# A change to a kernel

A Trainium2 kernel in raw Bass. Each change is traced through the code before it is run; then its result is given, and at the end why.

## The inputs

From the reference program:

~~~python
kernel_name = 'mk_gnn_resnorm_d1_gnn_r8_b42399'
_drawn_inputs = setup_inputs
def setup_inputs(seed: int=0):
    np.random.seed(seed)
    _w = jnp.asarray
    def _rec_inputs():
        import jax
        import jax.numpy as jnp
        _gk = jax.random.key(seed)
        x = -0.000202 + 1 * jax.random.normal(jax.random.fold_in(_gk, 1), (12500, 128), jnp.float32)
        _s = jax.random.randint(jax.random.fold_in(_gk, 2), (200000,), 0, 12500, jnp.int32)
        _d = jax.random.randint(jax.random.fold_in(_gk, 3), (200000,), 0, 12500, jnp.int32)
        _loop = jnp.arange(12500, dtype=jnp.int32)
        src = jnp.concatenate([_s, _d, _loop])
        dst = jnp.concatenate([_d, _s, _loop])
        _o = jnp.argsort(dst, stable=True)
        src = src[_o]
        dst = dst[_o]
        return (x, src, dst)
    x, src, dst = _rec_inputs()
    def _L0_gnn_setup():
        import jax, jax.numpy as jnp
        import numpy as np
        N_NODES = 6250
        N_EDGES = 100000
        IN_FEAT = 128
        OUT_FEAT = 128
        key = jax.random.key(seed)
        ks = jax.random.split(key, 9)
        s = 1.0 / np.sqrt(IN_FEAT)
        return {'x': jax.random.normal(ks[0], (N_NODES, IN_FEAT), dtype=jnp.float32), 'src': jax.random.randint(ks[1], (N_EDGES,), 0, N_NODES), 'dst': jax.random.randint(ks[2], (N_EDGES,), 0, N_NODES), 'W1': jax.random.uniform(ks[3], (IN_FEAT, OUT_FEAT), jnp.float32, -s, s), 'b1': jax.random.uniform(ks[4], (OUT_FEAT,), jnp.float32, -s, s), 'W2': jax.random.uniform(ks[5], (OUT_FEAT, 1), jnp.float32, -s, s), 'b2': jax.random.uniform(ks[6], (1,), jnp.float32, -s, s), 'W4': jax.random.uniform(ks[7], (IN_FEAT, OUT_FEAT), jnp.float32, -s, s), 'b4': jax.random.uniform(ks[8], (OUT_FEAT,), jnp.float32, -s, s)}
    _L0_gnn_all = _L0_gnn_setup()
    _L0_gnn_in = {k: v for k, v in _L0_gnn_all.items() if k in ('W1', 'b1', 'W2', 'b2', 'W4', 'b4')}
    del _L0_gnn_all
    return {'x': x, 'src': src, 'dst': dst, 'L0_gnn_W1': _L0_gnn_in['W1'], 'L0_gnn_b1': _L0_gnn_in['b1'], 'L0_gnn_W2': _L0_gnn_in['W2'], 'L0_gnn_b2': _L0_gnn_in['b2'], 'L0_gnn_W4': _L0_gnn_in['W4'], 'L0_gnn_b4': _L0_gnn_in['b4']}
def setup_inputs(seed=0):
    import zlib
    import numpy as np
    out = dict(_drawn_inputs(seed))
    spreads = {}
    factors = {'L0_gnn_b1': 26.638}
    for name, (base, spread) in spreads.items():
        noise = np.random.default_rng([zlib.crc32(name.encode()), seed]).standard_normal(out[name].shape)
        drawn = base * np.exp(spread * noise) if base else spread * noise
        out[name] = jnp.asarray(drawn.astype(out[name].dtype))
    for name, factor in factors.items():
        out[name] = (out[name] * factor).astype(out[name].dtype)
    return out
~~~

## The kernel

This version passes the check below. Parts that the changes do not touch are left out, as marked.

~~~python
import concourse.bass as bass
from concourse import mybir
from contextlib import ExitStack
FP32 = mybir.dt.float32
BF16 = mybir.dt.bfloat16
I32 = mybir.dt.int32
ALU = mybir.AluOpType
ACT = mybir.ActivationFunctionType
AX = mybir.AxisListType
P = 128
F = 128
EPS = 1e-5
ROUND = 12582912.0
BT = 7
NB = 4
K = BT * NB
CHUNK = K * P
BATCH = BT * P
NEAR = 42
WK = 3 * NEAR
SW = F + 2
RB = 6
SB = 3
SLOTS = 4
DB = 2
HELD = 21
EARLY = 3
PACE = {10: 12, 13: 18, 16: 24}
PAIRS = (BT + 1) // 2
STEPS = 4
GT = 4
COLS = 8
BANKS = 6
STAGES = 4
GU = 4
ZR = 10
class Sizes:
    def __init__(self, nodes, edges):
# ... lines 39 to 49 left out
        self.last_base = nodes - P
        self.gp = max(n for n in range(1, P) if edges % (n * GU) == 0 and nodes % (n * GU) == 0)
        self.edge_turns = edges // (self.gp * GU)
        self.node_tiles = nodes // self.gp
# ... lines 54 to 56 left out
        self.held = [(h + 1) * self.batches // (HELD + 1) for h in range(HELD)]
        assert min(b - a for a, b in zip([0] + self.held, self.held)) > PAIRS * STEPS and self.groups > 16
class Chain:
    def __init__(self, eng, sem, before):
        self.eng, self.sem, self.count = eng, sem, before
    def __call__(self, ins):
        ins.then_inc(self.sem, 1)
        self.count = self.count + 1
        self.eng.wait_ge(self.sem, self.count)
def wait(eng, sem, value):
    if value > 0:
        eng.wait_ge(sem, value)
def build(nc, x, src, dst, W1, b1, W2, b2, W4, b4, x_cols, x_turned, src_tiles, dst_tiles, firsts, out):
    z = Sizes(x.shape[0], src.shape[0])
    with ExitStack() as ctx:
        def sb(name, shape, dt=FP32):
            return ctx.enter_context(nc.sbuf_tensor(name, shape, dt))
        def ps(name, shape, dt=FP32):
            return ctx.enter_context(nc.psum_tensor(name, shape, dt))
        def sem(name):
            return ctx.enter_context(nc.semaphore(name))
        def sems(name, n):
            return [sem(f"{name}{i}") for i in range(n)]
        acc = nc.dram_tensor("acc", (z.nodes + P, F + 1), FP32, kind="Internal").ap()
        table = nc.dram_tensor("table", (z.nodes, 2 * F), FP32, kind="Internal").ap()
        parts_of = nc.dram_tensor("parts_of", (SLOTS, 3 * P, F), BF16, kind="Internal").ap()
        w14 = sb("w14", [P, 2 * F])
        w2 = sb("w2", [P, 1])
        w2_rows = sb("w2_rows", [P, F])
        b1_col = sb("b1_col", [P, 1])
        b1_rows = sb("b1_rows", [P, F])
        b2_col = sb("b2_col", [P, 1])
        b4_rows = sb("b4_rows", [P, F])
        ones_col = sb("ones_col", [P, 1])
        ident = sb("ident", [P, P])
# ... lines 92 to 95 left out
        before = sb("before", [P, P])
# ... lines 97 to 114 left out
        hot_ne = sb("hot_ne", [P, 2, BATCH], BF16)
        hot_en = sb("hot_en", [P, SB, BT, P])
        diff = sb("diff", [P, BT, F])
        logit = sb("logit", [P, 2, BT])
        scaled_x = sb("scaled_x", [P, SB, BT, SW])
        window = sb("window", [P, 3, F])
        winT = sb("winT", [P, 2, P])
        lin = sb("lin", [P, 3, F])
        own = sb("own", [P, F])
        rest = sb("rest", [P, F])
        stage = sb("stage", [P, 2, 3, F], BF16)
        carry_sel = sb("carry_sel", [P, 2, P])
        sums = sb("sums", [P, SW])
        sw1 = sb("sw1", [P, 1])
        mix = sb("mix", [P, F])
# ... lines 130 to 142 left out
        def in_arena(n):
            lo = taken[0]
            taken[0] = lo + n
            assert taken[0] <= RB * BT * 2 * F
            return arena[:, lo:lo + n]
        dst_at = in_arena(z.tiles).bitcast(I32)
        first_i = in_arena(z.batches + 1).bitcast(I32)
# ... lines 150 to 154 left out
        g_src = in_arena(1).bitcast(I32)
        g_dst = in_arena(1).bitcast(I32)
        g_xs = in_arena(F)
        g_xd = in_arena(F)
        g_theta = in_arena(F)
        g_thetaT = in_arena(P)
        g_hidden = in_arena(P)
        g_wgt = in_arena(1)
        g_dst_f = in_arena(1)
        g_same = in_arena(P)
        g_earlier = in_arena(P)
        g_dup = in_arena(1)
        g_shift = in_arena(1)
        g_to_f = in_arena(1)
        g_to = in_arena(1).bitcast(I32)
        g_terms = in_arena(F + 1)
        g_rows = in_arena(F + 1)
        g_acc = in_arena(F + 1)
        g_x = in_arena(F)
        g_xT = in_arena(P)
        g_lin = in_arena(F)
        g_mix = in_arena(F)
        ps_z = [ps(f"ps_z{n}", [P, 2 * GT, F]) for n in range(2)]
        ps_sum = ps("ps_sum", [P, 512])
        ps_win = ps("ps_win", [P, 512])
        ps_log = ps("ps_log", [P, 512])
        ps_hid = ps("ps_hid", [P, 512])
        ps_col = ps_log[:, P:2 * P]
        ps_base = ps_log[:, 2 * P:2 * P + z.chunks]
        ps_near = ps_win[:, 0:z.batches + 1]
        ps_group = [ps_z[0][:, 0:GT, :], ps_z[0][:, GT:2 * GT, :], ps_z[1][:, 0:GT, :], ps_z[1][:, GT:2 * GT, :]] + [
            bank[:, :].rearrange("p (t f) -> p t f", f=F) for bank in (ps_hid, ps_sum)]
        ps_rel = [ps_z[n][:, 0:GT, :].rearrange("p t f -> p (t f)") for n in range(2)]
        def ps_wgt(g):
            lo = (g % 2) * BT
            return ps_log[:, lo:lo + tiles_of(g)]
        const_in = sem("const_in")
        w_in = sem("w_in")
        iota_done = sem("iota_done")
        const_chain = sem("const_chain")
        const_done = sem("const_done")
        src_in = sems("src_in", EARLY + 1)
        dst_in = sem("dst_in")
        first_in = sem("first_in")
        base_chain = sem("base_chain")
        base_ready = sem("base_ready")
        rel_ready = sem("rel_ready")
        group_in = sems("group_in", COLS)
        turned = sem("turned")
        turn_copied = sem("turn_copied")
        table_out = sems("table_out", STAGES)
        window_in = sems("window_in", 3)
        win_ready = sem("win_ready")
        own_ready = sem("own_ready")
        win_read = sem("win_read")
        high_ready = sem("high_ready")
        rest_ready = sem("rest_ready")
# ... lines 212 to 233 left out
        summed = sem("summed")
        sums_out = sem("sums_out")
        carry_ready = sem("carry_ready")
        rows_chain = sem("rows_chain")
# ... lines 238 to 258 left out
        (g_theta_ready, g_thetaT_ready, g_thetaT_copied, g_hid_ready, g_relu_ready, g_logit_ready,
         g_wgt_ready, g_terms_ready, g_dst_ready, g_spread, g_same_ready, g_to_ready, g_sum_ready,
         g_rows_ready, g_xT_ready, g_xT_copied, g_lin_ready, g_y_ready, g_chain, gn_chain) = [
            sem(name) for name in (
# ... lines 263 to 265 left out
                "g_xT_copied", "g_lin_ready", "g_y_ready", "g_chain", "gn_chain")]
        last_chunk = z.chunks - 1
        all_batches = z.batches + 1
        first_tiles = RB * BT
        def chunk_of(g):
            return min(g // NB, last_chunk)
        def chunk_and_place(g):
            return chunk_of(g), g - chunk_of(g) * NB
        def end_of(c):
            return all_batches if c == last_chunk else (c + 1) * NB
        def tiles_of(g):
            return z.tail_tiles if g == z.batches else BT
        held_no = {g: h for h, g in enumerate(z.held)}
        ringed = [g for g in range(all_batches) if g not in held_no]
        place = {g: n for n, g in enumerate(ringed)}
        def slot_of(g):
            return (place[g] % RB) * BT
        def landed(g):
            return 16 * (BT * (place[g] // RB) + tiles_of(g))
        def held_step(g):
            for h, at in enumerate(z.held):
                n = g - (z.held[h - 1] + 1 if h else 0)
                if g < at:
                    return (h, n // STEPS, n % STEPS) if 0 <= n < PAIRS * STEPS else None
            return None
        def pair(q):
            return range(2 * q, min(BT, 2 * q + 2))
        def wait_for_table(eng):
            for s in range(STAGES):
                eng.wait_ge(table_out[s], 16 * len(range(s, z.groups, STAGES)))
            eng.wait_ge(x_copied, 16 * z.groups)
        def by_chunk(a, k):
            return a[:, 0:z.chunks * k].rearrange("p (c k) -> p c k", k=k)
        def by_batch(a):
            return a[:, 0:z.chunks * K].rearrange("p (c k) -> p c k", k=BT)
        def spread_over(a, n, k):
            return a[:, 0:n].rearrange("p (c a) -> p c a", a=1).to_broadcast([P, n, k])
        def place_bases(dve):
            v = nc.vector
            link = Chain(dve, base_chain, 0)
            dve.wait_ge(first_in, 16)
            n, c = z.batches, z.chunks
            link(v.tensor_scalar(base_i[:, :], by_chunk(first_i, NB)[:, :, 0], z.last_base, None, ALU.min))
            v.tensor_tensor(by_chunk(near_off, NB), by_chunk(first_i, NB), spread_over(base_i, c, NB), ALU.subtract)
            link(v.tensor_tensor(near_off[:, n:n + 1], first_i[:, n:n + 1], base_i[:, c - 1:c], ALU.subtract))
            link(v.tensor_scalar(near_off[:, :], near_off[:, :], 0.0, float(P - NEAR), ALU.max, ALU.min))
            link(v.tensor_scalar(near_row[:, :], near_off[:, :], 3.0, None, ALU.mult))
            v.tensor_copy(base_f[:, :], base_i[:, :]).then_inc(base_ready, 1)
            dve.wait_ge(base_ready, 1)
            v.tensor_tensor(by_chunk(neg_ids, NB), by_chunk(near_off, NB), spread_over(base_f, c, NB), ALU.add)
            link(v.tensor_tensor(neg_ids[:, n:n + 1], near_off[:, n:n + 1], base_f[:, c - 1:c], ALU.add))
            v.tensor_scalar(neg_ids[:, :], neg_ids[:, :], node_no[:, :], -1.0, ALU.add, ALU.mult).then_inc(base_ready, 1)
            v.tensor_copy(ps_base, base_f[:, :]).then_inc(base_ready, 1)
            v.tensor_copy(ps_near, near_off[:, :]).then_inc(base_ready, 1)
            link(v.tensor_tensor(step[:, 1:c], base_f[:, 0:c - 1], base_f[:, 1:c], ALU.subtract))
        def place_rel(dve):
            v = nc.vector
            dve.wait_ge(dst_in, 16)
            dve.wait_ge(base_ready, 4)
            lo = z.chunks * K
            v.tensor_tensor(by_chunk(rel, K), by_chunk(dst_at, K), spread_over(ps_base, z.chunks, K), ALU.subtract)
            v.tensor_tensor(rel[:, lo:z.tiles], dst_at[:, lo:z.tiles],
                            base_i[:, last_chunk:z.chunks].to_broadcast([P, z.tiles - lo]), ALU.subtract)\
                .then_inc(rel_ready, 1)
            dve.wait_ge(rel_ready, 1)
        def in_table(a, k):
            return a.rearrange("(p i) f -> p i f", i=z.each)[:, k * GT:(k + 1) * GT, :]
        def load_group(sp, k):
            s = k % COLS
            sp.dma_start(group_cols[:, s, :, :], x_turned[:, k * GT:(k + 1) * GT, :]).then_inc(group_in[s], 16)
        def copy_x(sp, k):
            each = z.nodes // z.groups
            sp.dma_start(table[k * each:(k + 1) * each, F:2 * F], x[k * each:(k + 1) * each, :]).then_inc(x_copied, 16)
        def project_group(pe, k):
            s, bank = k % COLS, ps_group[k % BANKS]
            pe.wait_ge(group_in[s], 16 * (k // COLS + 1))
            wait(pe, turn_copied, k - BANKS + 1)
            for t in range(GT):
                last = nc.tensor.matmul(bank[0:z.tp, t, :], group_cols[:, s, t, :], w14[:, 0:F],
                                        start=True, stop=True)
            last.then_inc(turned, 1)
        def copy_group(act, k):
            s = k % STAGES
            act.wait_ge(turned, k + 1)
            wait(act, table_out[s], 16 * (k // STAGES))
            act.sem_inc(act_gate, 1)
            nc.scalar.copy(group_u[0:z.tp, s, :, :], ps_group[k % BANKS][0:z.tp, :, :]).then_inc(turn_copied, 1)
            act.wait_ge(turn_copied, k + 1)
            act.dma_start(in_table(table, k)[:, :, 0:F], group_u[0:z.tp, s, :, :]).then_inc(table_out[s], 16)
        def turn_held(pe, h, q):
            pe.wait_ge(held_in, 16 * BT * HELD)
            wait(pe, held_u_copied, h * PAIRS + q)
            for t, e in enumerate(pair(q)):
                last = nc.tensor.transpose(ps_hid[:, t * P:(t + 1) * P], held_x[:, h * BT + e, :], ident[:, :])
            last.then_inc(heldT_ready, 1)
        def copy_heldT(act, h, q):
            n = len(pair(q))
            act.wait_ge(heldT_ready, h * PAIRS + q + 1)
            wait(act, held_u_ready, h * PAIRS + q)
            nc.scalar.copy(held_xT[:, 0:n, :], ps_hid[:, 0:n * P].rearrange("p (t e) -> p t e", e=P))\
                .then_inc(heldT_copied, 1)
        def project_held(pe, h, q):
            pe.wait_ge(heldT_copied, h * PAIRS + q + 1)
            for t, e in enumerate(pair(q)):
                last = nc.tensor.matmul(ps_hid[:, (2 + t) * P:(3 + t) * P], held_xT[:, t, :], w14[:, 0:F],
                                        start=True, stop=True)
            last.then_inc(held_u_ready, 1)
        def copy_held(act, h, q):
            n = len(pair(q))
            act.wait_ge(held_u_ready, h * PAIRS + q + 1)
            if h:
                act.wait_ge(z_read, z.held[h - 1] + 1)
            nc.scalar.copy(held_u[:, 2 * q:2 * q + n, :],
                           ps_hid[:, 2 * P:(2 + n) * P].rearrange("p (t f) -> p t f", f=F)).then_inc(held_u_copied, 1)
        def load_parts(sp, g):
            buf = g % (2 * NB)
            row = sp.value_load(near_row[0:1, g:g + 1], min_val=0, max_val=3 * (P - NEAR))
            sp.dma_start(parts[0:WK, buf, :], parts_of[chunk_of(g) % SLOTS, bass.ds(row, WK), :])\
                .then_inc(parts_in[buf], 16)
        def store_parts(sp, c):
            sp.wait_ge(low_ready, c + 1)
            sp.sem_inc(sp_gate, 1)
            sp.dma_start(parts_of[c % SLOTS, :, :].rearrange("(p m) f -> p m f", m=3), stage[:, c % 2, :, :])\
                .then_inc(parts_out[c % 2], 16)
            if 0 < c < last_chunk:
                wait(sp, rows_done, c - 1)
                sp.wait_ge(win_ready, c)
                sp.sem_inc(sp_gate, 1)
                load_window(sp, c + 1)
            sp.wait_ge(parts_out[c % 2], 16 * (c // 2 + 1))
            sp.sem_inc(sp_gate, 1)
            for g in range(c * NB, end_of(c)):
                load_parts(sp, g)
        def load_window(sp, c):
            base = sp.value_load(base_i[0:1, c:c + 1], min_val=0, max_val=z.last_base)
            sp.dma_start(winT[:, c % 2, :], x_cols[:, bass.ds(base, P)]).then_inc(window_in[c % 3], 16)
            sp.dma_start(window[:, c % 3, :], x[bass.ds(base, P), :]).then_inc(window_in[c % 3], 16)
        def store_result(sp, c):
            sp.wait_ge(y_ready, c + 1)
            if c:
                sp.wait_ge(y_out[(c - 1) % 2], 16 * ((c - 1) // 2 + 1))
            sp.sem_inc(sp_gate, 1)
            base = sp.value_load(base_i[0:1, c:c + 1], min_val=0, max_val=z.last_base)
            sp.dma_start(out[bass.ds(base, P), :], yout[:, c % 2, :]).then_inc(y_out[c % 2], 16)
        def load_src(sp, lo, hi, to):
            sp.dma_start(src_at[:, lo:hi], src_tiles[:, lo:hi]).then_inc(to, 16)
        def windows_sync(sp):
            for h in range(EARLY):
                load_src(sp, z.held[h] * BT, z.held[h] * BT + BT, src_in[h])
            sp.dma_start(first_i[:, :], firsts.rearrange("(a b) -> a b", a=1).to_broadcast([P, all_batches]))\
                .then_inc(first_in, 16)
            for to, what in ((w14[:, 0:F], W1), (w14[:, F:2 * F], W4)):
                sp.dma_start(to, what).then_inc(w_in, 16)
            for k in range(COLS):
                load_group(sp, k)
            for h in range(EARLY + 1):
                lo = z.held[h - 1] * BT + BT if h else 0
                load_src(sp, lo, z.held[h] * BT if h < EARLY else z.tiles, src_in[EARLY])
            for to, what in ((w2[:, :], W2),
                             (b1_rows[:, :], b1.rearrange("(a o) -> a o", a=1).to_broadcast([P, F])),
                             (b4_rows[:, :], b4.rearrange("(a o) -> a o", a=1).to_broadcast([P, F])),
                             (w2_rows[:, :], W2.rearrange("f a -> a f").to_broadcast([P, F])),
                             (b1_col[:, :], b1.rearrange("(p a) -> p a", a=1)),
# ... lines 429 to 441 left out
            store_parts(sp, 0)
            for c in range(last_chunk + 1):
                if c < last_chunk:
                    store_parts(sp, c + 1)
                if c:
                    store_result(sp, c - 1)
            store_result(sp, last_chunk)
            for q in range(2):
                sp.wait_ge(y_out[q], 16 * len(range(q, last_chunk + 1, 2)))
            sp.sem_inc(sp_gate, 1)
        def windows_gpsimd(pool):
            for h, g in enumerate(z.held):
                if h <= EARLY:
                    pool.wait_ge(src_in[h], 16 if h < EARLY else 16 * (EARLY + 1))
                    pool.sem_inc(pool_gate, 1)
                if h in PACE:
# ... lines 458 to 464 left out
            pool.sem_inc(pool_gate, 1)
            for n, g in enumerate(ringed):
                if n >= RB:
                    pool.wait_ge(scaled, ringed[n - RB] + 1)
                    pool.sem_inc(pool_gate, 1)
                if n >= 2:
                    pool.wait_ge(z_ready, ringed[n - 2] + 1)
                for t in range(tiles_of(g)):
                    ids = bass.IndirectOffsetOnAxis(ap=src_at[:, g * BT + t:g * BT + t + 1], axis=0)
                    nc.gpsimd.indirect_dma_start(gath[:, slot_of(g) + t, :], None, table, ids)\
                        .then_inc(gathered[place[g] % RB], 16)
        def windows_tensor(pe):
            def own_side(g):
                b, buf = g % 2, g % (2 * NB)
                wait(pe, relu_ready, g - 1)
                pe.wait_ge(parts_in[buf], 16 * (g // (2 * NB) + 1))
                pe.wait_ge(hot_ready, g + 1)
                for t in range(tiles_of(g)):
                    last = nc.tensor.matmul(ps_z[b][:, t, :], hot_ne[0:WK, b, t * P:(t + 1) * P],
                                            parts[0:WK, buf, :], start=True, stop=True)
                last.then_inc(z_ready, 1)
            def carry(c):
                pe.wait_ge(carry_ready, c)
                pe.wait_ge(sums_out, c)
                nc.tensor.matmul(ps_sum[:, 0:SW], carry_sel[:, c % 2, :], sums[:, :], start=True, stop=False)
            def add_up(g):
                b = g % SB
                stop = g + 1 == end_of(chunk_of(g))
                pe.wait_ge(hot_en_ready, g + 1)
                pe.wait_ge(scaled, g + 1)
                pe.wait_ge(wgt_col_ready, g + 1)
                for t in range(tiles_of(g)):
                    last = nc.tensor.matmul(ps_sum[:, 0:SW], hot_en[:, b, t, :], scaled_x[:, b, t, :],
                                            start=(g == 0 and t == 0), stop=(stop and t == tiles_of(g) - 1))
                last.then_inc(summed, 1)
            def project_window(c):
                pe.wait_ge(window_in[c % 3], 32 * (c // 3 + 1))
                wait(pe, win_read, c)
                nc.tensor.matmul(ps_win[:, 0:2 * F], winT[:, c % 2, :], w14[:, :], start=True, stop=True)\
                    .then_inc(win_ready, 1)
            pe.wait_ge(w_in, 16 * 2)
            for k in range(z.groups):
                project_group(pe, k)
                if k == z.groups // 2:
                    pe.wait_ge(judged, 1)
                    project_window(0)
            pe.wait_ge(turn_copied, z.groups)
            check_tensor(pe)
            for g in range(2):
                own_side(g)
            project_window(1)
            for g in range(all_batches):
                c, j = chunk_and_place(g)
                if g + 2 < all_batches:
                    own_side(g + 2)
                if j == 2 and c + 2 <= last_chunk:
                    project_window(c + 2)
                if j == 0 and c:
                    carry(c)
                add_up(g)
                if held_step(g):
                    h, q, step_no = held_step(g)
                    if step_no == 0:
                        turn_held(pe, h, q)
                    if step_no == 2:
                        project_held(pe, h, q)
        def windows_scalar(act):
            def load_dst_rows(p):
                lo, hi = p * DB * BATCH, min(z.edges, (p + 1) * DB * BATCH)
                nc.scalar.dma_start(dst_rows[0:WK, p % 2, 0:hi - lo],
                                    dst[lo:hi].rearrange("(a e) -> a e", a=1).to_broadcast([WK, hi - lo]))\
                    .then_inc(rows_of_dst_in[p % 2], 16)
            def distance(g):
                b, p, lo = g % 2, g // DB, g % DB * BATCH
                n = tiles_of(g) * P if g < z.batches else z.left
                wait(act, hot_ready, g - 1)
                act.wait_ge(rows_of_dst_in[p % 2], 16 * (p // 2 + 1))
                nc.scalar.activation(away[0:WK, b, 0:n], dst_rows[0:WK, p % 2, lo:lo + n], ACT.Abs,
                                     bias=neg_ids[0:WK, g:g + 1]).then_inc(away_ready, 1)
            def one_hot(g):
                b = g % 2
                n = tiles_of(g) * P if g < z.batches else z.left
                wait(act, z_ready, g - 1)
                act.wait_ge(away_ready, g + 1)
                nc.scalar.activation(hot_ne[0:WK, b, 0:n], away[0:WK, b, 0:n], ACT.Relu, bias=ones_col[0:WK, :],
                                     scale=-1.0).then_inc(hot_ready, 1)
            def gate(g):
                b, n = g % 2, tiles_of(g)
                wait(act, summed, g + 1 - SB)
                act.wait_ge(logit_ready, g + 1)
                nc.scalar.activation(ps_wgt(g), logit[:, b, 0:n], ACT.Sigmoid, bias=b2_col[:, :])\
                    .then_inc(wgt_ready, 1)
                nc.scalar.activation(scaled_x[:, g % SB, 0:n, F], logit[:, b, 0:n], ACT.Sigmoid, bias=b2_col[:, :])\
                    .then_inc(wgt_col_ready, 1)
            def high(c):
                act.wait_ge(own_ready, c + 1)
                wait(act, parts_out[c % 2], 16 * (c // 2))
                nc.scalar.copy(stage[:, c % 2, 0, :], own[:, :]).then_inc(high_ready, 1)
            def mid(c):
                act.wait_ge(rest_ready, c + 1)
                nc.scalar.copy(stage[:, c % 2, 1, :], rest[:, :]).then_inc(mid_ready, 1)
            for p in range(2):
                load_dst_rows(p)
            for k in range(z.groups):
                copy_group(act, k)
                if k == z.groups // 2 + 3:
                    high(0)
                if k == z.groups // 2 + 6:
                    mid(0)
            act.wait_ge(const_in, 16 * 6)
            act.wait_ge(base_ready, 2)
            for g in range(3):
                distance(g)
                one_hot(g)
            load_dst_rows(2)
            for g in range(all_batches):
                c, j = chunk_and_place(g)
                if j == 1 and c < last_chunk:
                    mid(c + 1)
                gate(g)
                if j == 0 and c < last_chunk:
                    high(c + 1)
                if g + 3 < all_batches:
                    distance(g + 3)
                    one_hot(g + 3)
                if g % DB == 0 and g + 3 + DB < all_batches:
                    load_dst_rows((g + 2) // DB + 2)
                if held_step(g):
                    h, q, step_no = held_step(g)
                    if step_no == 1:
                        copy_heldT(act, h, q)
                    if step_no == 3:
                        copy_held(act, h, q)
        def inverse_root(link):
            v = nc.vector
            link(v.tensor_scalar(var[:, :], mv[:, 1:2], EPS, None, ALU.add))
            v.tensor_scalar(neg_half[:, :], var[:, :], -0.5, None, ALU.mult)
            link(v.tensor_scalar(bits[:, :], var[:, :].bitcast(I32), 1, None, ALU.logical_shift_right))
            link(v.tensor_scalar(rstd[:, :].bitcast(I32), bits[:, :], -1.0, float(0x5F3759DF), ALU.mult, ALU.add))
            for _ in range(3):
                link(v.scalar_tensor_tensor(square[:, :], rstd[:, :], rstd[:, :], neg_half[:, :],
                                            ALU.mult, ALU.mult))
                link(v.scalar_tensor_tensor(rstd[:, :], square[:, :], 1.5, rstd[:, :], ALU.add, ALU.mult))
        ROWS, NORM = 4, 9
        def windows_vector(dve):
            v = nc.vector
            def difference(g):
                b, n = g % 2, tiles_of(g)
                dve.wait_ge(z_ready, g + 1)
                if g in held_no:
                    dve.wait_ge(held_u_copied, (held_no[g] + 1) * PAIRS)
                    u = held_u[:, 0:n, :]
                else:
                    dve.wait_ge(gathered[place[g] % RB], landed(g))
                    u = gath[:, slot_of(g):slot_of(g) + n, 0:F]
                v.tensor_tensor(ps_z[b][:, 0:n, :], ps_z[b][:, 0:n, :], u, ALU.subtract).then_inc(z_read, 1)
                dve.wait_ge(z_read, g + 1)
            def weigh(g):
                b, n = g % 2, tiles_of(g)
                wait(dve, logit_ready, g)
                v.scalar_tensor_tensor(diff[:, 0:n, :], ps_z[b][:, 0:n, :], 0.0,
                                       w2_rows[:, :].rearrange("p (a f) -> p a f", a=1).to_broadcast([P, n, F]),
                                       ALU.max, ALU.mult).then_inc(relu_ready, 1)
            def add_logit(g):
                b, n = g % 2, tiles_of(g)
                wait(dve, wgt_col_ready, g - 1)
                dve.wait_ge(relu_ready, g + 1)
                v.tensor_reduce(logit[:, b, 0:n], diff[:, 0:n, :], AX.X, ALU.add).then_inc(logit_ready, 1)
            def one_hot_rows(g):
                b, n, lo = g % SB, tiles_of(g), g * BT
                wait(dve, summed, g + 1 - SB)
                v.tensor_tensor(hot_en[:, b, 0:n, :],
                                ps_col.rearrange("p (a n) -> p a n", a=1).to_broadcast([P, n, P]),
                                rel[:, lo:lo + n].rearrange("p (t a) -> p t a", a=1).to_broadcast([P, n, P]),
                                ALU.is_equal).then_inc(hot_en_ready, 1)
            def scale_rows(g):
                b, n = g % 2, tiles_of(g)
                rows = held_x[:, held_no[g] * BT:held_no[g] * BT + n, :] if g in held_no else \
                    gath[:, slot_of(g):slot_of(g) + n, F:2 * F]
                dve.wait_ge(wgt_ready, g + 1)
                v.tensor_tensor(scaled_x[:, g % SB, 0:n, 0:F], rows,
                                ps_wgt(g).rearrange("p (t a) -> p t a", a=1).to_broadcast([P, n, F]), ALU.mult)\
                    .then_inc(scaled, 1)
            def take_sums(c):
                dve.wait_ge(summed, end_of(c))
                v.tensor_copy(sums[:, :], ps_sum[:, 0:SW]).then_inc(sums_out, 1)
            def take_window(c):
                dve.wait_ge(win_ready, c + 1)
                wait(dve, low_ready, c)
                v.tensor_tensor(own[:, :], ps_win[:, 0:F], b1_rows[:, :], ALU.add).then_inc(own_ready, 1)
                wait(dve, rows_done, c - 2)
                v.tensor_tensor(lin[:, c % 3, :], ps_win[:, F:2 * F], b4_rows[:, :], ALU.add).then_inc(win_read, 1)
            def take_high(c):
                dve.wait_ge(high_ready, c + 1)
                v.tensor_tensor(rest[:, :], own[:, :], stage[:, c % 2, 0, :], ALU.subtract).then_inc(rest_ready, 1)
            def low(c):
                dve.wait_ge(mid_ready, c + 1)
                v.tensor_tensor(stage[:, c % 2, 2, :], rest[:, :], stage[:, c % 2, 1, :], ALU.subtract)\
                    .then_inc(low_ready, 1)
            def select_carry(c):
                v.tensor_scalar(carry_sel[:, c % 2, :], col_minus_row[:, :], step[:, c:c + 1], None,
                                ALU.is_equal).then_inc(carry_ready, 1)
            def finish_rows(c):
                link = Chain(dve, rows_chain, c * ROWS)
                dve.wait_ge(sums_out, c + 1)
                dve.wait_ge(win_read, c + 1)
                link(v.tensor_scalar(sw1[:, :], sums[:, F:F + 1], 1.0, None, ALU.add))
                link(v.scalar_tensor_tensor(mix[:, :], window[:, c % 3, :], sw1[:, :],
                                            sums[:, 0:F], ALU.mult, ALU.subtract))
                v.scalar_tensor_tensor(y[:, :], lin[:, c % 3, :], sums[:, F + 1:F + 2],
                                       mix[:, :], ALU.mult, ALU.add).then_inc(rows_done, 1)
                dve.wait_ge(rows_done, c + 1)
                link(v.bn_stats(stats[:, :], y[:, :]))
                dve.sem_inc(dve_gate, 1)
                link(v.bn_aggr(mv[:, :], stats[:, :]))
            def normalise(c):
                link = Chain(dve, norm_chain, c * NORM)
                inverse_root(link)
                dve.sem_inc(dve_gate, 1)
                wait(dve, y_out[c % 2], 16 * (c // 2))
                v.scalar_tensor_tensor(yout[:, c % 2, :], y[:, :], mv[:, 0:1], rstd[:, :].to_broadcast([P, F]),
                                       ALU.subtract, ALU.mult).then_inc(y_ready, 1)
            def judge(piece):
                lo, full, n = z.chunks * K, z.full_tiles, z.last_rows
                behind = dst_at.bitcast(FP32)
                link = Chain(dve, judge_chain, JUDGE[piece])
                if piece == 0:
                    link(v.memset(extremes[:, :], 0.0))
                    v.tensor_reduce(extremes[:, 0:1], rel[:, 0:full], AX.X, ALU.max)
                    v.tensor_reduce(extremes[:, 1:2], rel[:, 0:full], AX.X, ALU.min)
                    link(v.tensor_copy(extremes[0:n, 2:3], rel[0:n, full:z.tiles]))
                if piece == 1:
                    v.tensor_tensor(by_batch(behind), by_batch(rel), spread_over(ps_near, z.batches, BT), ALU.subtract)
                    link(v.tensor_tensor(behind[:, lo:z.tiles], rel[:, lo:z.tiles],
                                         near_off[:, z.batches:z.batches + 1].to_broadcast([P, z.tiles - lo]),
                                         ALU.subtract))
                if piece == 2:
                    v.tensor_reduce(extremes[:, 3:4], behind[:, 0:full], AX.X, ALU.max)
                    v.tensor_reduce(extremes[:, 4:5], behind[:, 0:full], AX.X, ALU.min)
                    v.tensor_copy(extremes[0:n, 5:6], behind[0:n, full:z.tiles])
                    v.tensor_reduce(extremes[:, 6:7], step[:, 1:z.chunks], AX.X, ALU.max)
                    link(v.tensor_reduce(extremes[:, 7:8], step[:, 1:z.chunks], AX.X, ALU.min))
                if piece == 3:
                    for w, (e, most) in enumerate(((0, P - 1.0), (2, P - 1.0), (3, NEAR - 1.0), (5, NEAR - 1.0), (6, 0.0))):
                        v.tensor_scalar(wrong[:, w:w + 1], extremes[:, e:e + 1], most, None, ALU.is_gt)
                    for w, (e, least) in enumerate(((1, 0.0), (2, 0.0), (4, 0.0), (5, 0.0), (7, -float(P)))):
                        v.tensor_scalar(wrong[:, 5 + w:6 + w], extremes[:, e:e + 1], least, None, ALU.is_lt)
                    v.tensor_scalar(wrong[:, 10:11], base_f[:, 0:1], 0.0, None, ALU.not_equal)
                    link(v.tensor_scalar(wrong[:, 11:12], base_f[:, last_chunk:z.chunks], float(z.last_base), None,
                                         ALU.not_equal))
                    v.tensor_reduce(bad[:, :], wrong[:, :], AX.X, ALU.add).then_inc(judged, 1)
            place_bases(dve)
            place_rel(dve)
            select_carry(1)
            for piece in range(len(JUDGE)):
                judge(piece)
            dve.wait_ge(const_in, 16 * 6)
            take_window(0)
            take_high(0)
            low(0)
            check_vector(dve)
            for g in range(all_batches):
                c, j = chunk_and_place(g)
                difference(g)
                weigh(g)
                if j == 1 and c < last_chunk:
                    low(c + 1)
                one_hot_rows(g)
                add_logit(g)
                if j == 0 and c < last_chunk:
                    take_window(c + 1)
                if j == 1 and c:
                    take_sums(c - 1)
                scale_rows(g)
                if j == 0 and c < last_chunk:
                    take_high(c + 1)
                if j == 1 and c:
                    finish_rows(c - 1)
                if j == 2 and c:
                    normalise(c - 1)
                if j == 3 and c + 2 <= last_chunk:
                    select_carry(c + 2)
            take_sums(last_chunk)
            finish_rows(last_chunk)
            normalise(last_chunk)
        JUDGE = (0, 2, 3, 4)
        def constants_gpsimd(pool):
            nc.gpsimd.iota(col_minus_row[:, :], [[1, P]], base=0, channel_multiplier=-1,
                           allow_small_or_imprecise_dtypes=True).then_inc(iota_done, 1)
            nc.gpsimd.iota(row_no[:, :], [[0, 1]], base=0, channel_multiplier=1,
                           allow_small_or_imprecise_dtypes=True).then_inc(iota_done, 1)
        def constants_vector(dve):
            v = nc.vector
            dve.wait_ge(iota_done, 2)
            link = Chain(dve, const_chain, 0)
            v.tensor_scalar(ident[:, :], col_minus_row[:, :], 0.0, None, ALU.is_equal)
            v.tensor_scalar(before[:, :], col_minus_row[:, :], 0.0, None, ALU.is_lt)
            v.tensor_scalar(ps_col, col_minus_row[:, :], row_no[:, :], None, ALU.add)
            link(v.tensor_scalar(part_no[:, :], row_no[:, :], 1.0, 1.0 / 3.0, ALU.subtract, ALU.mult))
            link(v.tensor_scalar(node_no[:, :], part_no[:, :], ROUND, None, ALU.add))
            link(v.tensor_scalar(node_no[:, :], node_no[:, :], ROUND, None, ALU.subtract))
            v.memset(ones_col[:, :], 1.0)
            v.memset(scaled_x[:, :, :, F + 1:SW], 1.0)
            v.memset(hot_ne[:, :, :], 0.0)
            v.tensor_scalar(spare_row[:, :], row_no[:, :], float(z.nodes), None, ALU.add).then_inc(const_done, 1)
            dve.wait_ge(const_done, 1)
        def check_tensor(pe):
            pe.wait_ge(judged, 1)
            nc.tensor.matmul(ps_log[0:1, 0:1], bad[:, :], ones_col[:, :], start=True, stop=True)\
                .then_inc(total_ready, 1)
        def check_vector(dve):
            link = Chain(dve, flag_chain, 0)
            dve.wait_ge(total_ready, 1)
            link(nc.vector.tensor_scalar(flag_f[0:1, :], ps_log[0:1, 0:1], 1.0, None, ALU.min))
            nc.vector.tensor_copy(flag[0:1, :], flag_f[0:1, :]).then_inc(flag_ready, 1)
        G, tiles = z.gp, z.edge_turns * GU
        def edge_tiles(eng, tile):
            with eng.Fori(0, z.edge_turns) as i:
                for u in range(GU):
                    tile(i * GU + u, i, u)
        def node_tiles(eng, tile):
            with eng.Fori(0, z.node_tiles // GU) as i:
                for u in range(GU):
                    tile(i * GU + u, i, u)
# ... lines 789 to 799 left out
            def edge(t, i, u):
                sp.wait_ge(g_tile, t + 1)
                sp.dma_start(g_src[0:G, :], src[bass.ds(t * G, G)].rearrange("(p a) -> p a", a=1))\
                    .then_inc(g_ids_in[u], 16)
                sp.dma_start(g_dst[0:G, :], dst[bass.ds(t * G, G)].rearrange("(p a) -> p a", a=1))\
                    .then_inc(g_ids_in[u], 16)
            def node(n, i, u):
                sp.dma_start(g_acc[0:G, :], acc[bass.ds(n * G, G), :]).then_inc(g_node_in[u], 16)
                sp.dma_start(g_x[0:G, :], x[bass.ds(n * G, G), :]).then_inc(g_node_in[u], 16)
                sp.wait_ge(g_y_ready, n + 1)
                sp.dma_start(out[bass.ds(n * G, G), :], yout[0:G, 0, :]).then_inc(g_node_out[u], 16)
                sp.wait_ge(g_node_out[u], 16 * (i + 1))
                sp.sem_inc(sp_gate, 1)
# ... lines 813 to 815 left out
        def general_gpsimd(pool):
            def edge(t, i, u):
# ... lines 818 to 825 left out
                nc.gpsimd.indirect_dma_start(acc, bass.IndirectOffsetOnAxis(ap=g_to[0:G, :], axis=0),
                                             g_rows[0:G, :], None, compute_op=ALU.add)\
                    .then_inc(g_added[u], 16)
                pool.wait_ge(g_added[u], 16 * (i + 1))
                pool.sem_inc(g_tile, 1)
            edge_tiles(pool, edge)
        def general_tensor(pe):
            def edge(t, i, u):
                pe.wait_ge(g_theta_ready, t + 1)
                nc.tensor.transpose(ps_rel[1][:, 0:G], g_theta[0:G, :], ident[0:G, 0:G])\
                    .then_inc(g_thetaT_ready, 1)
                pe.wait_ge(g_dst_ready, t + 1)
                nc.tensor.matmul(ps_rel[0][0:G, 0:G], g_dst_f[0:G, :].to_broadcast([G, G]), ident[0:G, 0:G],
                                 start=True, stop=True).then_inc(g_spread, 1)
                pe.wait_ge(g_thetaT_copied, t + 1)
                nc.tensor.matmul(ps_hid[:, 0:G], w14[:, 0:F], g_thetaT[:, 0:G], start=True, stop=True)\
                    .then_inc(g_hid_ready, 1)
                pe.wait_ge(g_relu_ready, t + 1)
                nc.tensor.matmul(ps_log[0:G, 0:1], g_hidden[:, 0:G], w2[:, :], start=True, stop=True)\
                    .then_inc(g_logit_ready, 1)
                pe.wait_ge(g_same_ready, t + 1)
                pe.wait_ge(g_terms_ready, t + 1)
                nc.tensor.matmul(ps_sum[0:G, 0:F + 1], g_same[0:G, 0:G], g_terms[0:G, :],
                                 start=True, stop=True).then_inc(g_sum_ready, 1)
            def node(n, i, u):
                pe.wait_ge(g_node_in[u], 32 * (i + 1))
                nc.tensor.transpose(ps_rel[1][:, 0:G], g_x[0:G, :], ident[0:G, 0:G]).then_inc(g_xT_ready, 1)
                pe.wait_ge(g_xT_copied, n + 1)
                nc.tensor.matmul(ps_win[0:G, 0:F], g_xT[:, 0:G], w14[:, F:2 * F], start=True, stop=True)\
                    .then_inc(g_lin_ready, 1)
            edge_tiles(pe, edge)
            node_tiles(pe, node)
        def general_scalar(act):
            def edge(t, i, u):
                act.wait_ge(g_thetaT_ready, t + 1)
                nc.scalar.copy(g_thetaT[:, 0:G], ps_rel[1][:, 0:G]).then_inc(g_thetaT_copied, 1)
                act.wait_ge(g_hid_ready, t + 1)
                nc.scalar.activation(g_hidden[:, 0:G], ps_hid[:, 0:G], ACT.Relu, bias=b1_col[:, :])\
                    .then_inc(g_relu_ready, 1)
                act.wait_ge(g_logit_ready, t + 1)
                nc.scalar.activation(g_wgt[0:G, :], ps_log[0:G, 0:1], ACT.Sigmoid, bias=b2_col[0:G, :])\
                    .then_inc(g_wgt_ready, 1)
            def node(n, i, u):
                act.wait_ge(g_xT_ready, n + 1)
                nc.scalar.copy(g_xT[:, 0:G], ps_rel[1][:, 0:G]).then_inc(g_xT_copied, 1)
            edge_tiles(act, edge)
            node_tiles(act, node)
        def general_vector(dve):
            EDGE, NODE = 4, 14
# ... lines 875 to 878 left out
            def edge(t, i, u):
# ... lines 880 to 900 left out
                dve.wait_ge(g_sum_ready, t + 1)
                v.tensor_copy(g_rows[0:G, :], ps_sum[0:G, 0:F + 1]).then_inc(g_rows_ready, 1)
            def node(n, i, u):
                link = Chain(dve, gn_chain, n * NODE)
# ... lines 905 to 918 left out
        def unless_placed(eng, general):
            eng.wait_ge(flag_ready, 1)
            asked = eng.value_load(flag[0:1, :], min_val=0, max_val=1)
            with eng.If(asked > 0):
                general(eng)
        block = ctx.enter_context(nc.Block())
        @block.sync
        def _(sp):
            windows_sync(sp)
            unless_placed(sp, general_sync)
        @block.gpsimd
        def _(pool):
            constants_gpsimd(pool)
            windows_gpsimd(pool)
            unless_placed(pool, general_gpsimd)
        @block.tensor
        def _(pe):
            pe.wait_ge(const_done, 1)
            windows_tensor(pe)
            unless_placed(pe, general_tensor)
        @block.scalar
        def _(act):
            act.wait_ge(const_done, 1)
            windows_scalar(act)
            unless_placed(act, general_scalar)
        @block.vector
        def _(dve):
            constants_vector(dve)
            windows_vector(dve)
            unless_placed(dve, general_vector)
_INS = ["x", "src", "dst", "L0_gnn_W1", "L0_gnn_b1", "L0_gnn_W2", "L0_gnn_b2", "L0_gnn_W4", "L0_gnn_b4"]
# ... lines 950 to 962 left out
def kernel(**inputs):
    import concourse.bacc as _bacc
    from concourse import mybir as _mybir
    from concourse.bass_utils import run_bass_kernel_spmd as _run
    nc = _bacc.Bacc("TRN2", target_bir_lowering=False, num_devices=1)
    arrays = lay_out(inputs)
    args = [nc.dram_tensor(name, a.shape, _mybir.dt.from_np(a.dtype), kind="ExternalInput").ap()
            for name, a in arrays.items()]
    out = nc.dram_tensor("out", arrays["in_x"].shape, _mybir.dt.float32, kind="ExternalOutput").ap()
    build(nc, *args, out)
    r = _run(nc, [arrays], core_ids=[0])
    return r.results[0]["out"]
~~~

## The check

Each version is built for the chip and then run in the instruction-level simulator with its race detector on. The run must end, and the outputs must be finite and agree with the reference within bounds. A version can fail by a data race, a semaphore race, a deadlock, NaN or inf, wrong values, a read of memory that it has not written, or a refusal by the build. The simulator fills memory that was never written with NaN and refuses most reads of bytes that still belong to an earlier tile.

## Change 1, to the kernel above

~~~diff
--- before.py
+++ after.py
@@ -176,6 +176,7 @@
         g_mix = in_arena(F)
         ps_z = [ps(f"ps_z{n}", [P, 2 * GT, F]) for n in range(2)]
         ps_sum = ps("ps_sum", [P, 512])
+        ps_sums = [ps_sum[:, n * 256:n * 256 + SW] for n in range(2)]
         ps_win = ps("ps_win", [P, 512])
         ps_log = ps("ps_log", [P, 512])
         ps_hid = ps("ps_hid", [P, 512])
@@ -486,16 +487,17 @@
             def carry(c):
                 pe.wait_ge(carry_ready, c)
                 pe.wait_ge(sums_out, c)
-                nc.tensor.matmul(ps_sum[:, 0:SW], carry_sel[:, c % 2, :], sums[:, :], start=True, stop=False)
+                nc.tensor.matmul(ps_sums[c % 2], carry_sel[:, c % 2, :], sums[:, :], start=False, stop=False)
             def add_up(g):
                 b = g % SB
-                stop = g + 1 == end_of(chunk_of(g))
+                c, j = chunk_and_place(g)
+                stop = g + 1 == end_of(c)
                 pe.wait_ge(hot_en_ready, g + 1)
                 pe.wait_ge(scaled, g + 1)
                 pe.wait_ge(wgt_col_ready, g + 1)
                 for t in range(tiles_of(g)):
-                    last = nc.tensor.matmul(ps_sum[:, 0:SW], hot_en[:, b, t, :], scaled_x[:, b, t, :],
-                                            start=(g == 0 and t == 0), stop=(stop and t == tiles_of(g) - 1))
+                    last = nc.tensor.matmul(ps_sums[c % 2], hot_en[:, b, t, :], scaled_x[:, b, t, :],
+                                            start=(j == 0 and t == 0), stop=(stop and t == tiles_of(g) - 1))
                 last.then_inc(summed, 1)
             def project_window(c):
                 pe.wait_ge(window_in[c % 3], 32 * (c // 3 + 1))
@@ -519,9 +521,9 @@
                     own_side(g + 2)
                 if j == 2 and c + 2 <= last_chunk:
                     project_window(c + 2)
-                if j == 0 and c:
+                add_up(g)
+                if j == 1 and c:
                     carry(c)
-                add_up(g)
                 if held_step(g):
                     h, q, step_no = held_step(g)
                     if step_no == 0:
@@ -647,7 +649,7 @@
                     .then_inc(scaled, 1)
             def take_sums(c):
                 dve.wait_ge(summed, end_of(c))
-                v.tensor_copy(sums[:, :], ps_sum[:, 0:SW]).then_inc(sums_out, 1)
+                v.tensor_copy(sums[:, :], ps_sums[c % 2]).then_inc(sums_out, 1)
             def take_window(c):
                 dve.wait_ge(win_ready, c + 1)
                 wait(dve, low_ready, c)
@@ -715,7 +717,6 @@
                     v.tensor_reduce(bad[:, :], wrong[:, :], AX.X, ALU.add).then_inc(judged, 1)
             place_bases(dve)
             place_rel(dve)
-            select_carry(1)
             for piece in range(len(JUDGE)):
                 judge(piece)
             dve.wait_ge(const_in, 16 * 6)
@@ -742,8 +743,8 @@
                     finish_rows(c - 1)
                 if j == 2 and c:
                     normalise(c - 1)
-                if j == 3 and c + 2 <= last_chunk:
-                    select_carry(c + 2)
+                if j == 3 and c < last_chunk:
+                    select_carry(c + 1)
             take_sums(last_chunk)
             finish_rows(last_chunk)
             normalise(last_chunk)
~~~

### Trace

1. The diff, hunk by hunk.
   - Names: `ps_sums` is added, two views of the one tensor `ps_sum` ([P, 512] FP32). They cover columns 0:130 and 256:386, since SW = 130.
   - `carry(c)`: the output moves to `ps_sums[c % 2]`, with `start=False`. It still waits on `carry_ready` and `sums_out`.
   - `add_up(g)`: the output moves to `ps_sums[c % 2]`. `start` is set at j = 0, t = 0 of every chunk, not only at g = 0.
   - PE loop: `add_up(g)` now comes first, and `carry(c)` follows it at j = 1 instead of preceding it at j = 0.
   - `take_sums(c)`: the source is `ps_sums[c % 2]`.
   - DVE: `select_carry(1)` leaves the prologue, and the loop calls `select_carry(c + 1)` at j = 3 if c < last_chunk.

2. Shapes and banks. 512 FP32 are 2 KiB per partition, exactly one bank. The second view ends at column 386, inside that bank. Both views therefore lie in one bank and span all four quadrants. The matmul output is 130 columns and the DVE copy takes one FP32 PSUM input, both legal. No SBUF tensor grows.

3. Loop sizes. The edges number 2·200000 + 12500 = 412500, so there are 3223 tiles of 128 rows. With BT = 7 that suggests 460 full batches and a tail of 3 tiles. `z.batches` and `z.chunks` are set in lines left out; 115 chunks of NB = 4 fit the printed use. Chunk 0 is g = 0..3, chunk 57 is g = 228..231, and chunk 114 is g = 456..460 with j up to 4. Every chunk has a j = 1, so each carry is issued.

4. Do the carry selectors arrive in time? `select_carry(1)` runs at g = 3 and raises `carry_ready` to 1. `carry(1)` is at g = 5 and waits for 1. In the middle, `select_carry(57)` runs at g = 227, before `carry(57)` at g = 229. The last, `select_carry(114)`, runs at g = 455 and `carry(114)` waits for 114 at g = 457. The producer of `step[:, 1:c]` is followed by the wait in `link(...)`, long before. The counts agree.

5. Can a selector be overwritten while it is read? `select_carry(3)` at g = 11 writes half 1, which `carry(1)` read. At g = 11 DVE has passed `wait(dve, summed, g + 1 - SB)`, value 9. The ninth increment belongs to `add_up(8)`, behind `carry(1)` in PE order. The Trainium skill's page on TensorE says matmuls start and complete in program order, so this closes.

6. Does `carry(c)` close a cycle? For c = 1, PE runs `add_up(5)`, which waits for `scaled` at 6. DVE issues `take_sums(0)` before `scale_rows(5)` in that iteration, and it needs only `summed` ≥ 4, supplied by `add_up(3)`. PE then meets `sums_out` ≥ 1 already satisfied. For c = 114, `take_sums(113)` comes before `scale_rows(457)` and needs `summed` ≥ 456, available after `add_up(455)`. No cycle appears.

7. Does the new `start=True` spoil a sum? At g = 4, t = 0 the matmul on half 1 clears the written bits of the whole bank, half 0 included. Per the Trainium skill's page on PSUM, only bits are cleared and data stays. Chunk 0 issued its last matmul at g = 3, so no later accumulation into half 0 needs those bits. In half 1, t = 0 sets the bits of all 130 columns; t = 1..6, batch 5, `carry(1)`, and batches 6 and 7 add. The sum is the old set of terms in another order. At g = 8 half 0 restarts with overwrite. The numbers hold.

8. Is half 0 restarted before it was copied? `add_up(8)` follows `carry(1)` on PE, which waited for `sums_out` ≥ 1, the copy of chunk 0. The `sums` buffer is rewritten by `take_sums(1)` at g = 9 after `summed` ≥ 8, and `add_up(7)` follows `carry(1)`. Both close by byte.

9. Is the copy of chunk c - 1 still apart from PE writes in the same bank? The old order was `add_up(3)`, then `carry(1)` with `pe.wait_ge(sums_out, c)`, then `add_up(4)`. No write to the bank could begin before the copy ended. In the new order `add_up(4)` waits only for:
   - `hot_en_ready` ≥ 5, from DVE iteration 4;
   - `scaled` ≥ 5, from `scale_rows(4)`;
   - `wgt_col_ready` ≥ 5, from ACT `gate(4)`.

   `take_sums(0)` lies in DVE iteration 5, after all of these, so none orders the copy before the seven matmuls.

10. Does the reverse order exist, `add_up(4)` finished before `take_sums(0)`? `summed` would have to be waited to 5, or the increment of a later PE instruction waited for, by DVE or through an engine that DVE waits on. Between `scale_rows(4)` and the copy, DVE executes:
    - `take_high(2)`: `high_ready` from ACT, which PE does not gate by `add_up(4)`;
    - `difference(5)`: `z_ready` ≥ 6, from `own_side(5)`, issued on PE before `add_up(3)`; the gather or held wait is for older work;
    - `low(2)` at j = 1: `mid_ready` from ACT;
    - `one_hot_rows(5)`: `summed` ≥ 3;
    - `add_logit(5)`: `wgt_col_ready` ≥ 4;
    - `take_sums(0)`: `summed` ≥ 4.

    Through ACT, `gate(4)` waits `summed` ≥ 2. ACT's `distance` and `one_hot` wait on `hot_ready` and `z_ready`, and the latter for g + 3 = 7 is value 6. None needs the fifth `summed`.

11. So `add_up(4)` writes columns 256:386 of the bank while DVE's read of columns 0:130 of the same bank is unordered with it. The bytes are disjoint, the bank and all quadrants are shared. The Trainium skill's page on PSUM says a TensorE write and a VectorE read of one bank and quadrant collide even at disjoint columns, and wants guarding by bank. The same holds for chunk 57: `add_up(228)` against `take_sums(56)` at g = 229; and at the end, `add_up(456)` against `take_sums(113)` at g = 457. The later `add_up(5)` is ordered, since `scaled` ≥ 6 follows the copy. Chunk 114's own copy waits `summed` ≥ 461, also ordered.

12. Does timing hide it? Four large DVE operations lie between `scale_rows(4)` and the copy, so the seven matmuls may often end first. That is a likely schedule, not an order: PE also has `own_side(6)` and possibly `project_window` waits ahead of an `add_up`. No semaphore closes the gap.

13. The other banks. `ps_log` is written by ACT in `gate(g)` after `logit_ready`, and DVE next touches it after `wgt_ready`. `ps_win` is ordered by `win_ready` and `win_read`. The diff changes neither. The general path uses `ps_sum` only under the flag, after the windows have ended.

14. Weighing. Counts, values, selectors and carries hold. The one fault is the removed `sums_out` barrier before the first batch of each chunk, with both halves in one bank. It recurs from chunk 1 on, as a lack of order rather than a certain overlap. The forecast is a PSUM bank conflict reported as a race; the remaining doubt is whether accesses to disjoint columns are reported when the schedule keeps them apart.

Verdict before the run: it fails with a data race (chance of passing: 33 in 100).

### Result

The version failed with a data race.

~~~text
PsumBankConflict: PSUM bank conflict (core 0): DVE READ(ps_sum) and the earlier PE WRITE(ps_sum) both use PSUM bank 4, partitions 0-31, and nothing orders them: the earlier instruction is PE instruction #192 and engine DVE is only synchronized with PE instructions through #178.
Prior Instruction I-23661 :  PE Matmult out=[dt.float32@ps_sum_set+256:[[512, 128], [1, 130]]] in=[dt.float32@scaled_x_set+1690:[[2730, 128], [1, 130]], dt.float32@hot_en_set+1664:[[2688, 128], [1, 128]]] start_tensor_calc=False stop_tensor_calc=False tile_size=(128, 128) tile_position=(0, 0)  update:S[summed]++1
Current Instruction I-40389 : DVE TensorCopy wait:S[summed]>=4 out=[dt.float32@sums_set:[[130, 128], [1, 130]]] in=[dt.float32@ps_sum_set:[[512, 128], [1, 130]]]  update:S[sums_out]++1
~~~

## Why change 1 failed

Another version passed the same check. Against the failing version (the hunks that bear on the fault; one other is left out):

~~~diff
--- before.py
+++ after.py
@@ -176,13 +176,18 @@
         g_mix = in_arena(F)
         ps_z = [ps(f"ps_z{n}", [P, 2 * GT, F]) for n in range(2)]
         ps_sum = ps("ps_sum", [P, 512])
-        ps_sums = [ps_sum[:, n * 256:n * 256 + SW] for n in range(2)]
         ps_win = ps("ps_win", [P, 512])
         ps_log = ps("ps_log", [P, 512])
         ps_hid = ps("ps_hid", [P, 512])
         ps_col = ps_log[:, P:2 * P]
         ps_base = ps_log[:, 2 * P:2 * P + z.chunks]
         ps_near = ps_win[:, 0:z.batches + 1]
+        turns = [ps_sum, ps_win]
+        def ps_sums(c):
+            return turns[c % 2][:, 0:SW]
+        def ps_window(c):
+            bank = ps_win if c == 1 else turns[(c + 1) % 2]
+            return bank[:, 2 * F:4 * F]
         ps_group = [ps_z[0][:, 0:GT, :], ps_z[0][:, GT:2 * GT, :], ps_z[1][:, 0:GT, :], ps_z[1][:, GT:2 * GT, :]] + [
             bank[:, :].rearrange("p (t f) -> p t f", f=F) for bank in (ps_hid, ps_sum)]
         ps_rel = [ps_z[n][:, 0:GT, :].rearrange("p t f -> p (t f)") for n in range(2)]
@@ -487,7 +492,7 @@
             def carry(c):
                 pe.wait_ge(carry_ready, c)
                 pe.wait_ge(sums_out, c)
-                nc.tensor.matmul(ps_sums[c % 2], carry_sel[:, c % 2, :], sums[:, :], start=False, stop=False)
+                nc.tensor.matmul(ps_sums(c), carry_sel[:, c % 2, :], sums[:, :], start=False, stop=False)
             def add_up(g):
                 b = g % SB
                 c, j = chunk_and_place(g)
@@ -496,13 +501,14 @@
                 pe.wait_ge(scaled, g + 1)
                 pe.wait_ge(wgt_col_ready, g + 1)
                 for t in range(tiles_of(g)):
-                    last = nc.tensor.matmul(ps_sums[c % 2], hot_en[:, b, t, :], scaled_x[:, b, t, :],
+                    last = nc.tensor.matmul(ps_sums(c), hot_en[:, b, t, :], scaled_x[:, b, t, :],
                                             start=(j == 0 and t == 0), stop=(stop and t == tiles_of(g) - 1))
                 last.then_inc(summed, 1)
             def project_window(c):
                 pe.wait_ge(window_in[c % 3], 32 * (c // 3 + 1))
                 wait(pe, win_read, c)
-                nc.tensor.matmul(ps_win[:, 0:2 * F], winT[:, c % 2, :], w14[:, :], start=True, stop=True)\
+                wait(pe, sums_out, c - 2)
+                nc.tensor.matmul(ps_window(c), winT[:, c % 2, :], w14[:, :], start=True, stop=True)\
                     .then_inc(win_ready, 1)
             pe.wait_ge(w_in, 16 * 2)
             for k in range(z.groups):
@@ -584,8 +590,10 @@
                 if j == 1 and c < last_chunk:
                     mid(c + 1)
                 gate(g)
-                if j == 0 and c < last_chunk:
-                    high(c + 1)
+                if g == 0:
+                    high(1)
+                if j == 3 and c + 2 <= last_chunk:
+                    high(c + 2)
                 if g + 3 < all_batches:
                     distance(g + 3)
                     one_hot(g + 3)
@@ -649,13 +657,13 @@
                     .then_inc(scaled, 1)
             def take_sums(c):
                 dve.wait_ge(summed, end_of(c))
-                v.tensor_copy(sums[:, :], ps_sums[c % 2]).then_inc(sums_out, 1)
+                v.tensor_copy(sums[:, :], ps_sums(c)).then_inc(sums_out, 1)
             def take_window(c):
                 dve.wait_ge(win_ready, c + 1)
                 wait(dve, low_ready, c)
-                v.tensor_tensor(own[:, :], ps_win[:, 0:F], b1_rows[:, :], ALU.add).then_inc(own_ready, 1)
+                v.tensor_tensor(own[:, :], ps_window(c)[:, 0:F], b1_rows[:, :], ALU.add).then_inc(own_ready, 1)
                 wait(dve, rows_done, c - 2)
-                v.tensor_tensor(lin[:, c % 3, :], ps_win[:, F:2 * F], b4_rows[:, :], ALU.add).then_inc(win_read, 1)
+                v.tensor_tensor(lin[:, c % 3, :], ps_window(c)[:, F:2 * F], b4_rows[:, :], ALU.add).then_inc(win_read, 1)
             def take_high(c):
                 dve.wait_ge(high_ready, c + 1)
                 v.tensor_tensor(rest[:, :], own[:, :], stage[:, c % 2, 0, :], ALU.subtract).then_inc(rest_ready, 1)
@@ -732,8 +740,10 @@
                     low(c + 1)
                 one_hot_rows(g)
                 add_logit(g)
-                if j == 0 and c < last_chunk:
-                    take_window(c + 1)
+                if g == 0:
+                    take_window(1)
+                if j == 3 and c + 2 <= last_chunk:
+                    take_window(c + 2)
                 if j == 1 and c:
                     take_sums(c - 1)
                 scale_rows(g)
~~~

The message names `add_up(4)`: `hot_en_set+1664` is 1·896 + 6·128 and `scaled_x_set+1690` is 1·910 + 6·130, so g % SB = 1 and t = 6; `ps_sum_set+256` is the half of chunk 1. The reader, waiting for `summed` ≥ 4, is `take_sums(0)` on columns 0:130.

Both halves of `ps_sums` are one bank, 512 FP32 or 2 KiB. `add_up(g)` now precedes `carry(c)`, so `pe.wait_ge(sums_out, c)` no longer holds back batch 4. Its waits on `hot_en_ready` and `scaled` at 5 are met in DVE iteration 4, before `take_sums(0)` in iteration 5, and `wgt_col_ready` at 5 comes from ACT's `gate(4)`, which does not wait for that copy. In the other direction, the copy needs only four `summed`.

The deciding rule is in the message and the PSUM skill page: order accesses by bank and quadrant, even for disjoint columns.

The repair cures it. `turns = [ps_sum, ps_win]` puts neighbouring chunks in different banks. `ps_window(c)`, `wait(pe, sums_out, c - 2)` and the moved `take_window` calls keep window accesses off the active sum's bank.

A chip can be harmed: the skill page gives `PSUM_COLLISION`, status 1004 and wrong read data when the two overlap in time. Whether this timing makes them overlap is not run.

The trace in hindsight. The forecast was right. Steps 9 to 11 decided it: they name the lost `sums_out` wait, then exactly the pair of the message, `add_up(4)` against `take_sums(0)`, and show both directions unordered. The first six matmuls of that batch are equally uncovered; the message gives its last. PE #178 to #192 is 14 instructions, matching seven of `own_side(6)` and seven of `add_up(4)`. The doubt in step 14, whether disjoint columns are reported, is settled: they are. The weight that step 12 gave to likely timing did not matter, since the check asks for order. Step 3 used counts from left-out lines, but the failure does not depend on them. Step 9 puts `take_sums(0)` after all three signals without saying why for the third: `scale_rows(4)` waits for `wgt_ready`, and it is the wait of `take_high(2)` for `high(2)`, which ACT issues behind `gate(4)`, that orders the copy after the fifth `wgt_col_ready`. Its conclusion, that none of the three orders the copy before the matmuls, holds. The list in step 10 leaves out `weigh(5)`, which waits only for DVE's own `logit_ready` at 5 and changes nothing.

To carry over. When an accumulator is split into halves so that a new group starts before the old one is copied out, check that the halves lie in different PSUM banks or quadrants, or that a wait still orders the new matmuls with the copy.
